# A change to a kernel

A Trainium2 kernel in raw Bass. Each change is traced through the code before it is run; then its result is given, and at the end why.

## The inputs

From the reference program:

~~~python
kernel_name = 'mk_hybrid_d1_jaxref_r4_8c7cec'
~~~

The reference program's inputs, by name, type and shape:

~~~text
L0_attn_a_x: float32 [4, 1024, 256]
L0_attn_a_Wd_q_w: float32 [256, 128]
L0_attn_a_Wd_q_b: float32 [128]
L0_attn_a_Wu_q_w: float32 [128, 256]
L0_attn_a_Wu_q_b: float32 [256]
L0_attn_a_Wq_r_w: float32 [128, 256]
L0_attn_a_Wq_r_b: float32 [256]
L0_attn_a_Wk_r_w: float32 [256, 256]
L0_attn_a_Wk_r_b: float32 [256]
L0_attn_a_Wd_kv_w: float32 [256, 128]
L0_attn_a_Wd_kv_b: float32 [128]
L0_attn_a_Wu_k_w: float32 [128, 256]
L0_attn_a_Wu_k_b: float32 [256]
L0_attn_a_Wu_v_w: float32 [128, 256]
L0_attn_a_Wu_v_b: float32 [256]
L0_attn_a_Wo_w: float32 [256, 256]
L0_attn_a_Wo_b: float32 [256]
L0_attn_b_W_x: float32 [256, 256]
L0_attn_b_W_z: float32 [256, 256]
L0_attn_b_W_params: float32 [96, 256]
L0_attn_b_conv_w: float32 [256, 1, 4]
L0_attn_b_W_dt: float32 [256, 64]
L0_attn_b_b_dt: float32 [256]
L0_attn_b_A_log: float32 [256, 16]
L0_attn_b_D_param: float32 [256]
L0_attn_b_W_out: float32 [256, 256]
L0_ffn_W_fc: float32 [1024, 256]
L0_ffn_W_proj: float32 [256, 1024]
~~~

## The kernel

This version passes the check below. Parts that the changes do not touch are left out, as marked.

~~~python
import numpy as np
from contextlib import ExitStack
import concourse.bass as bass
from concourse import mybir
F32 = mybir.dt.float32
BF16 = mybir.dt.bfloat16
I32 = mybir.dt.int32
ALU = mybir.AluOpType
ACT = mybir.ActivationFunctionType
AX_X = mybir.AxisListType.X
P = 128
B, S, D = 4, 1024, 256
T = B * S
TW = 512
NT = T // TW
TPB = S // TW
DC = D // P
# ... lines 18 to 23 left out
FF = 4 * D
FC = FF // P
BLOCKS = TW // P
R = 64
NS = 16
TAPS = 4
# ... lines 30 to 33 left out
SROWS = len(Q_PARTS) * HD
MROWS = SROWS + 3
# ... lines 36 to 70 left out
class Mem:
# ... lines 72 to 74 left out
    def sb(self, name, shape, dt=F32, side=None):
        return self.ctx.enter_context(self.nc.sbuf_tensor(name, shape, dt, side=side))
    def bank(self, name):
        return self.ctx.enter_context(self.nc.psum_tensor(name, [P, TW], F32))
    def sem(self, name):
        sem = self.ctx.enter_context(self.nc.semaphore(name))
# ... lines 81 to 91 left out
def project(nc, io, x, vT, split_scr, begun):
    SIDES = 2
    with ExitStack() as ctx:
# ... lines 95 to 149 left out
        def _(sp):
            def load_x(t):
                if t >= 2:
                    sp.wait_ge(norm.scaled, BLOCKS * (t - 1))
                sp.dma_start(x[:, BLOCKS * t:BLOCKS * t + BLOCKS], x_dram[t]).then_inc(x_in[t % 2], 16)
# ... lines 155 to 220 left out
        def _(pe):
# ... lines 222 to 226 left out
            def latent(t, u):
# ... lines 228 to 231 left out
                for k in range(DC):
                    mm = nc.tensor.matmul(lat_bank[:], (wdq, wdkv)[u][:, k], xn[:, t % 2, k], start=(k == 0), stop=(k == DC - 1))
                mm.then_inc(proj_ready, 1)
            def rotary(t, side):
                for c in range(DC):
                    cols = slice(c * P, (c + 1) * P)
                    if side == 1:
                        if t:
                            pe.wait_ge(rotated, (t - 1) * SIDES * ROTS + ROTS + 2 * c + 2)
                        for k in range(DC):
                            mm = nc.tensor.matmul(rot_bank[c], wkr[:, k, cols], xn[:, t % 2, k],
                                                  start=(k == 0), stop=(k == DC - 1))
                    else:
                        pe.wait_ge(latent_kept, t * 2 + 2)
                        pe.wait_ge(rotated, t * SIDES * ROTS + 2 * c + 2)
                        mm = nc.tensor.matmul(rot_bank[c], wq[:, 1, cols], ct[:, 0], start=True, stop=True)
                    mm.then_inc(proj_ready, 1)
            def compact(t, side):
                for c in range(DC):
# ... lines 251 to 253 left out
                    mm = nc.tensor.matmul(comp_bank[c], wkc[:, cols] if side == 1 else wq[:, 0, cols], ct[:, side],
                                          start=True, stop=True)
                    mm.then_inc(proj_ready, 1)
            def values(t):
                pe.wait_ge(latent_kept, t * 2 + 1)
                pe.wait_ge(norm.kept, t * DC + DC)
                for pair in range(2):
                    for j in range(2):
                        tok = slice((2 * pair + j) * P, (2 * pair + j + 1) * P)
                        mm = nc.tensor.matmul(tr_bank[pair][:, j * D:(j + 1) * D], ct[:, 1, tok], wv[:], start=True, stop=True)
                    mm.then_inc(proj_ready, 1)
# ... lines 265 to 278 left out
            for c in range(DC):
                mm = nc.tensor.matmul(bias_bank[:, 0:D], bv_wide[:, c], wo[:, c], start=(c == 0), stop=(c == DC - 1))
            mm.then_inc(bias_made, 1)
            pe.wait_ge(stack_in, 2 * STACK_LOAD)
            for n in range(PAIRS):
# ... lines 284 to 290 left out
                for kh in range(2):
                    mm = nc.tensor.matmul(max_banks[n % 2][:, kh], begun["qs0"][0:SROWS, half, j, qt * P:(qt + 1) * P],
                                          begun["ks0"][0:SROWS, j, kh * TW:(kh + 1) * TW], start=True, stop=True)
                mm.then_inc(unit_ready, 1)
# ... lines 295 to 299 left out
        def _(act):
            nc.scalar.preload_act_table_set("natural_log_exp_and_others")
# ... lines 302 to 324 left out
            norm.guess(nc, act, 0)
            norm.scale(nc, act, 0, 0)
            norm.guess(nc, act, 1)
            keep_xn(0)
            act.wait_ge(consts_in, CONSTS)
            for t in range(NT):
# ... lines 331 to 342 left out
                if t + 2 < NT:
                    norm.guess(nc, act, t + 2)
# ... lines 345 to 445 left out
def attend(nc, io, x, vT, split_scr, begun, o_scr, recip_scr, early, done_with):
# ... lines 447 to 452 left out
    with ExitStack() as ctx:
# ... lines 454 to 466 left out
        score_bank = [m.ctx.enter_context(nc.psum_tensor(f"score_bank{i}", [P, 2, TW], F32)) for i in range(2)]
# ... lines 468 to 591 left out
        def _(pe):
# ... lines 593 to 605 left out
            def scores(g, r, s, pair):
                pe.wait_ge(probs_ready, g * 2 * STEPS + 2 * s + pair + 1)
                qh, kt = s // QT, s % QT
                for j in (2 * pair, 2 * pair + 1):
                    mm = nc.tensor.matmul(score_bank[pair][:, j % 2], ks[r][0:MROWS, j, kt * P:(kt + 1) * P],
                                          qs[r][0:MROWS, qh, j, :], start=True, stop=True)
                mm.then_inc(scores_ready, 1)
# ... lines 613 to 640 left out
            def pv(g, r, s):
# ... lines 642 to 648 left out
                for j in range(G):
                    mm = nc.tensor.matmul(o_bank[32 * j:32 * j + 32, :], vg[r][:, kt, j], probs[:, s % 2, j],
                                          start=(kt == 0), stop=(kt == QT - 1))
                mm.then_inc(pv_done, 1)
# ... lines 653 to 711 left out
class TokenNorm:
    def __init__(self, m, x, ident, tag, scaled_x=None):
        self.x, self.ident = x, ident
        self.stats, self.moments = m.sb("stats" + tag, [P, BLOCKS, 6]), m.sb("moments" + tag, [P, BLOCKS, 2])
        self.log_var, self.guess_rs, self.step, self.rs, self.neg_mean = (
            m.sb(n + tag, [P, BLOCKS]) for n in ("log_var", "guess_rs", "step", "rs", "neg_mean"))
        self.eps_col = m.sb("eps_col" + tag, [P, 1])
        self.scaled_x = m.sb("scaled_x" + tag, [P, BLOCKS, D]) if scaled_x is None else scaled_x
# ... lines 720 to 724 left out
    def statistics(self, nc, dve, k, t):
        if k:
            dve.wait_ge(self.guessed, 2 * k)
        for b in range(BLOCKS):
            nc.vector.bn_stats(self.stats[:, b], self.x[:, BLOCKS * t + b]).then_inc(self.counted, 1)
        for b in range(BLOCKS):
            dve.wait_ge(self.counted, BLOCKS * k + b + 1)
            nc.vector.bn_aggr(self.moments[:, b], self.stats[:, b]).then_inc(self.moments_made, 1)
    def guess(self, nc, act, k):
        if k:
            act.wait_ge(self.factors, k)
        else:
            act.wait_ge(self.set, 1)
        act.wait_ge(self.moments_made, BLOCKS * k + BLOCKS)
        nc.scalar.activation(self.log_var[:], self.moments[:, :, 1], ACT.Ln, bias=self.eps_col[:]).then_inc(self.guessed, 1)
        act.wait_ge(self.guessed, 2 * k + 1)
        nc.scalar.activation(self.guess_rs[:], self.log_var[:], ACT.Exp, scale=-0.5).then_inc(self.guessed, 1)
    def finish(self, nc, dve, k):
# ... lines 743 to 749 left out
        if k:
            dve.wait_ge(self.scaled, BLOCKS * k)
# ... lines 752 to 756 left out
    def scale(self, nc, act, k, t):
# ... lines 758 to 760 left out
        for b in range(BLOCKS):
            nc.scalar.activation(self.scaled_x[:, b], self.x[:, BLOCKS * t + b], ACT.Identity, bias=self.neg_mean[:, b:b + 1],
                                 scale=self.rs[:, b:b + 1]).then_inc(self.scaled, 1)
    def turn(self, nc, pe, k, banks):
        for b in range(BLOCKS):
            pe.wait_ge(self.scaled, BLOCKS * k + b + 1)
            for c in range(DC):
                mm = nc.tensor.transpose(banks[c][:, b * P:(b + 1) * P], self.scaled_x[:, b, c * P:(c + 1) * P], self.ident[:])
                if b == BLOCKS - 1:
                    mm.then_inc(self.turned, 1)
# ... lines 771 to 774 left out
def merge_heads(nc, io, x, o_scr, recip_scr, early, xn, ident, more_loads):
    with ExitStack() as ctx:
# ... lines 777 to 786 left out
        more_in, ident_in = m.sem("more_in_mh"), m.sem("ident_in_mh")
# ... lines 788 to 795 left out
        def _(sp):
# ... lines 797 to 807 left out
            for dst, src in more_loads:
                sp.dma_start(dst, src).then_inc(more_in, 16)
            sp.wait_ge(more_in, 16 * len(more_loads))
        @block.tensor
        def _(pe):
# ... lines 813 to 821 left out
            def project(t):
# ... lines 823 to 825 left out
                for b in range(BLOCKS):
                    for k in range(DC):
                        mm = nc.tensor.matmul(out_bank[t % 2][b // 2][:, b % 2 * D:(b % 2 + 1) * D],
                                              o_n[:, t % 2, k, b * P:(b + 1) * P], wo[:, k],
                                              start=(k == 0), stop=(k == DC - 1))
                    if b % 2:
                        mm.then_inc(out_ready, 1)
            spread_tile(0)
            for t in range(NT):
                if t + 1 < NT:
                    spread_tile(t + 1)
                if t == NT - 1:
                    pe.wait_ge(ident_in, 16)
                    norm.turn(nc, pe, 0, turn_bank)
                project(t)
        @block.gpsimd
        def _(pool):
            norm.start_pool(nc)
        @block.scalar
        def _(act):
            norm.guess(nc, act, 0)
            norm.scale(nc, act, 0, 0)
            norm.keep(nc, act, 0, turn_bank, lambda c: xn[:, 0, c])
        @block.vector
        def _(dve):
            def divide(t):
                if t >= LOADED:
                    dve.wait_ge(heads_in[t % LOADED], 16 * DC * (t // LOADED))
                if t >= 2:
                    dve.wait_ge(out_ready, DC * (t - 1))
                for c in range(DC):
                    dve.wait_ge(spread, DC * t + c + 1)
                    nc.vector.tensor_tensor(o_n[:, t % 2, c], o_in[:, t % LOADED, c], spread_bank[c][:], ALU.mult)\
                        .then_inc(divided, 1)
            def add(t):
                for i in range(2):
                    dve.wait_ge(out_ready, 2 * t + i + 1)
                    part = x[:, BLOCKS * t + 2 * i:BLOCKS * t + 2 * i + 2]
                    nc.vector.tensor_tensor(part, out_bank[t % 2][i][:].rearrange("p (j d) -> p j d", d=D), part, ALU.add)\
                        .then_inc(x_new, 1)
            divide(0)
            dve.wait_ge(sums_in, 16)
            split_recips(nc, dve, sums, recip_parts, recip_split)
            for t in range(NT):
                if t + 1 < NT:
                    divide(t + 1)
                if t == 3:
                    dve.wait_ge(x_new, 2)
                    norm.statistics(nc, dve, 0, 0)
                if t == 5:
                    norm.finish(nc, dve, 0)
                add(t)
def feed_weights(m, io, tag):
    wfc, wpr, xn = m.sb("wfc" + tag, [P, DC, FF]), m.sb("wpr" + tag, [P, FC, D]), m.sb("xn" + tag, [P, 2, DC, TW])
    return wfc, wpr, xn, [(wfc[:], io["W_fcT"].rearrange("(c p) f -> p c f", p=P)),
                          (wpr[:], io["W_projT"].rearrange("(f p) d -> p f d", p=P))]
BC = 6
SPLIT = 8
XN = 3
def first_scan_tile(m):
# ... lines 886 to 892 stand in the diff
    begun["bc_in"] = [m.sem(f"bc_in{i}") for i in range(BC)]
    begun["xn_out"], begun["xn_in"] = [m.sem(f"xn_out{i}") for i in range(2)], [m.sem(f"xn_in{i}") for i in range(XN)]
    begun["pads_out"] = m.sem("pads_out")
    return begun
def xn_tile(xn_scr, t):
    return xn_scr[t // TPB, :, :, TAPS - 1 + t % TPB * TW:TAPS - 1 + (t % TPB + 1) * TW]
def load_xn(sp, xn, xn_scr, t, xn_out, xn_in):
    sp.wait_ge(xn_out[t % 2], 16 * (t // 2 + 1))
    if t % TPB:
        sp.wait_ge(xn_out[(t - 1) % 2], 16 * ((t - 1) // 2 + 1))
    sp.dma_start(xn[:, t % XN], xn_scr[t // TPB, :, :, t % TPB * TW:t % TPB * TW + TAPS - 1 + TW]).then_inc(xn_in[t % XN], 16)
def bc_rows(bc_scr, t, n):
    return bc_scr[t].rearrange("(g n) t -> n g t", n=NS)[n].partition_broadcast(P)
def feed_forward(nc, x, tag, given, ident, out=None, xn_first=None, io=None, xn_scan=None, xn_scr=None, more_loads=(), w=None,
                 begun=None, bc_scr=None):
    BANKS = 4
    HALVES = 2
    with ExitStack() as ctx:
        m = Mem(nc, ctx)
        wfc, wpr, xn = given
        relu = m.sb("relu" + tag, [P, 2, TW])
        hid = m.sb("hid" + tag, [P, FC, TW])
        count = m.sb("count" + tag, [P, BLOCKS, D])
        own = TokenNorm(m, x, ident, tag + "o")
        hid_bank = [m.bank(f"hid_bank{i}" + tag) for i in range(BANKS)]
        y_bank = [m.bank(f"y_bank{i}" + tag) for i in range(HALVES)]
        turn_bank = [m.bank(f"turn_bank{c}" + tag) for c in range(DC)]
        hid_ready, relu_ready, hid_kept, y_ready, fired, x_new = (
            m.sem(n + tag) for n in ("hid_ready", "relu_ready", "hid_kept", "y_ready", "fired", "x_new"))
        if out is not None:
            x_out = m.sb("x_out" + tag, [P, BLOCKS, D])
            sent = [m.sem(f"sent{i}" + tag) for i in range(HALVES)]
            out_tiles = out.rearrange("b (i j p) d -> (b i) p j d", j=BLOCKS, p=P)
        if begun is not None:
            (exp_a, decay_set, small_summed, consts_set, taps_set, diag_set, bc_out_done, par_made, par_kept, u_made, u_kept,
             dt_made, split, soft_made, soft_step, one_made, bc_in, xn_out, xn_in, pads_out) = (begun[n] for n in (
                 "exp_a", "decay_set", "small_summed", "consts_set", "taps_set", "diag_set", "bc_out_done", "par_made",
                 "par_kept", "u_made", "u_kept", "dt_made", "split", "soft_made", "soft_step", "one_made", "bc_in",
                 "xn_out", "xn_in", "pads_out"))
            neg_a, a_col, is_small, not_small, a_den, a_rec = (w["decay"][:, i] for i in range(6))
            e_part, relu_part, log_part = (hid[:, 2 * i:2 * i + 2] for i in range(3))
            LOADS = 16 * len(more_loads)
# ... lines 935 to 941 stand in the diff
            return xn_first(c) if xn_first is not None and t == 0 else xn[:, t % 2, c]
        def y_of(b):
            return y_bank[b // 2][:, b % 2 * D:(b % 2 + 1) * D]
        @block.sync
        def _(sp):
            if begun is not None:
                for dst, src in more_loads:
                    sp.dma_start(dst, src).then_inc(more_in, 16)
                sp.wait_ge(consts_set, 1)
                for b in range(B):
                    sp.dma_start(xn_scr[b, :, :, 0:TAPS - 1], pads[:]).then_inc(pads_out, 16)
                sp.wait_ge(pads_out, 16 * B)
                for t in range(NT):
                    if t == NT - 1:
                        sp.wait_ge(par_kept, 1)
                        sp.dma_start(bc_scr[0], begun["par"][R:R + 2 * NS]).then_inc(bc_out_done, 16)
                        sp.wait_ge(bc_out_done, 16)
                        for n in range(BC):
                            sp.dma_start(begun["bc"][:, n], bc_rows(bc_scr, 0, n)).then_inc(bc_in[n], 16)
                    sp.wait_ge(forth.kept, DC * t + DC)
                    sp.dma_start(xn_tile(xn_scr, t), xn_out_sb[:, t % 2]).then_inc(xn_out[t % 2], 16)
                    if t < XN:
                        load_xn(sp, xn_scan, xn_scr, t, xn_out, xn_in)
# ... lines 965 to 972 stand in the diff
                for t in range(NT):
                    for i in range(HALVES):
                        sp.wait_ge(x_new, HALVES * t + i + 1)
                        sp.dma_start(out_tiles[t][:, 2 * i:2 * i + 2], x_out[:, 2 * i:2 * i + 2]).then_inc(sent[i], 16)
                for i in range(HALVES):
                    sp.wait_ge(sent[i], 16 * NT)
        @block.gpsimd
        def _(pool):
            own.start_pool(nc)
            if begun is not None:
                forth.start_pool(nc)
                nc.gpsimd.memset(pads[:], 0.0).then_inc(consts_set, 1)
                nc.gpsimd.memset(begun["ones"][:], 1.0).then_inc(consts_set, 1)
                pool.wait_ge(decay_set, 6)
                pool.wait_ge(more_in, LOADS)
                nc.gpsimd.tensor_tensor(begun["rec_diag"][:], ident[:].unsqueeze(1).to_broadcast([P, DC * NS, P]),
                                        a_rec.rearrange("p f n -> p (f n)").unsqueeze(2).to_broadcast([P, DC * NS, P]),
                                        ALU.mult).then_inc(diag_set, 1)
        @block.tensor
        def _(pe):
            def hidden(t, f):
                if t * FC + f >= BANKS:
                    pe.wait_ge(hid_kept, t * FC + f + 1 - BANKS)
                for c in range(DC):
                    mm = nc.tensor.matmul(hid_bank[f % BANKS][:], wfc[:, c, f * P:(f + 1) * P], xn_of(t, c),
                                          start=(c == 0), stop=(c == DC - 1))
                mm.then_inc(hid_ready, 1)
            def project(t, f, b):
                pe.wait_ge(hid_kept, t * FC + f + 1)
                if t and f == 0:
                    pe.wait_ge(fired, LIF_STEPS * (HALVES * (t - 1) + b // 2 + 1))
# ... lines 1004 to 1009 stand in the diff
                for f in range(FC):
                    hidden(t, f)
                    if f >= 3:
                        for b in (0, 2):
                            project(t, f - 3, b)
                    if f == FC - 2 and t and begun is not None:
                        pe.wait_ge(own.kept, DC * t)
                        forth.turn(nc, pe, t - 1, turn_bank)
                for f in range(FC - 3, FC):
                    for b in (0, 2):
                        project(t, f, b)
                if t + 1 < NT:
                    if t and begun is not None:
                        pe.wait_ge(forth.kept, DC * t)
# ... lines 1024 to 1051 stand in the diff
                nc.tensor.matmul(dt_banks[0][0:1, 0:1], begun["small_any"][:], begun["ones"][:], start=True, stop=True)\
                    .then_inc(small_summed, 1)
        @block.scalar
        def _(act):
            def keep_forth(t):
                if t >= 2:
                    act.wait_ge(xn_out[t % 2], 16 * (t // 2))
                forth.keep(nc, act, t, turn_bank, lambda c: xn_out_sb[:, t % 2, c])
            for t in range(NT):
                if begun is not None and t == NT - 1:
                    act.wait_ge(more_in, LOADS)
                    nc.scalar.activation(a_den, neg_a, ACT.Exp).then_inc(exp_a, 1)
                for f in range(FC):
                    act.wait_ge(hid_ready, t * FC + f + 1)
                    if t * FC + f >= 2:
                        act.wait_ge(hid_kept, t * FC + f - 1)
                    nc.scalar.activation(relu[:, f % 2], hid_bank[f % BANKS][:], ACT.Relu).then_inc(relu_ready, 1)
                    if begun is not None and t:
                        if f == 3:
                            forth.guess(nc, act, t - 1)
                        if f == 4:
                            forth.scale(nc, act, t - 1, t - 1)
                        if f == FC - 1:
                            keep_forth(t - 1)
                    if t + 1 < NT:
                        if f == 5:
                            own.guess(nc, act, t)
                        if f == 6:
                            own.scale(nc, act, t, t + 1)
                if t + 1 < NT:
                    own.keep(nc, act, t, turn_bank, lambda c: xn[:, (t + 1) % 2, c])
# ... lines 1083 to 1089 stand in the diff
                    nc.scalar.activation(relu_part[:, f], dt_banks[f][:], ACT.Relu, bias=w["b_dt"][:, f:f + 1])\
                        .then_inc(split, 1)
# ... lines 1092 to 1098 stand in the diff
                    act.wait_ge(split, 5 + f)
# ... lines 1100 to 1105 stand in the diff
                    nc.scalar.activation(begun["u0"][:, f], u_banks[f][:], ACT.Silu).then_inc(u_kept, 1)
                nc.scalar.preload_act_table_set("natural_log_exp_and_others")
                keep_forth(NT - 1)
        @block.vector
        def _(dve):
            def fire(t, i):
                seen = (t * HALVES + i) * LIF_STEPS
                n, y = count[:, 2 * i:2 * i + 2], y_bank[i][:].rearrange("p (j d) -> p j d", d=D)
                dve.wait_ge(y_ready, t * BLOCKS + 3 + i)
                nc.vector.tensor_scalar(n, y, THETA[0], None, ALU.is_gt).then_inc(fired, 1)
                for k in range(1, LIF_STEPS):
                    dve.wait_ge(fired, seen + k)
                    nc.vector.scalar_tensor_tensor(n, y, THETA[k], n, ALU.is_gt, ALU.add).then_inc(fired, 1)
                dve.wait_ge(fired, seen + LIF_STEPS)
                part = x[:, BLOCKS * t + 2 * i:BLOCKS * t + 2 * i + 2]
                if out is not None and t:
                    dve.wait_ge(sent[i], 16 * t)
                nc.vector.scalar_tensor_tensor(part if out is None else x_out[:, 2 * i:2 * i + 2], n, 1.0 / LIF_STEPS, part,
                                               ALU.mult, ALU.add).then_inc(x_new, 1)
            def make_taps(tap):
                dve.wait_ge(more_in, LOADS)
                nc.vector.tensor_tensor(w["wtap"][:, tap], w["wtap"][:, tap], w["wx"][:], ALU.mult).then_inc(taps_set, 1)
            def make_weights():
                for c in range(DC):
                    nc.vector.tensor_scalar(begun["d_diag"][:, c], ident[:], w["d_par"][:, c:c + 1], None, ALU.mult)\
                        .then_inc(taps_set, 1)
                dve.wait_ge(exp_a, 1)
                nc.vector.tensor_scalar(a_col, a_den, -1.0, None, ALU.mult).then_inc(decay_set, 1)
                dve.wait_ge(decay_set, 1)
                nc.vector.tensor_scalar(is_small, a_den, 1e-8, None, ALU.is_lt).then_inc(decay_set, 1)
                dve.wait_ge(decay_set, 2)
                nc.vector.tensor_scalar(not_small, is_small, -1.0, 1.0, ALU.mult, ALU.add).then_inc(decay_set, 1)
                dve.wait_ge(decay_set, 3)
                nc.vector.scalar_tensor_tensor(a_den, a_col, 1e-10, not_small, ALU.add, ALU.mult).then_inc(decay_set, 1)
                dve.wait_ge(decay_set, 4)
                nc.vector.tensor_tensor(a_den, a_den, is_small, ALU.add).then_inc(decay_set, 1)
                dve.wait_ge(decay_set, 5)
                nc.vector.reciprocal(a_rec, a_den).then_inc(decay_set, 1)
                nc.vector.tensor_copy(neg_a, is_small).then_inc(decay_set, 1)
                dve.wait_ge(decay_set, 7)
                nc.vector.tensor_reduce(begun["small_any"][:], neg_a.rearrange("p c n -> p (c n)"), AX_X, ALU.add)\
                    .then_inc(decay_set, 1)
            for t in range(NT):
                for f in range(FC):
                    dve.wait_ge(relu_ready, t * FC + f + 1)
                    nc.vector.scalar_tensor_tensor(hid[:, f], hid_bank[f % BANKS][:], 0.0, relu[:, f % 2],
                                                   ALU.max, ALU.mult).then_inc(hid_kept, 1)
                    if begun is not None and t:
                        if f == 2:
                            dve.wait_ge(x_new, HALVES * t)
                            forth.statistics(nc, dve, t - 1, t - 1)
                        if f == 3:
                            forth.finish(nc, dve, t - 1)
                    if t + 1 < NT:
                        if f == 4:
                            own.statistics(nc, dve, t, t + 1)
                        if f == 5:
                            own.finish(nc, dve, t)
                    if begun is not None and t == NT - 1 and f >= FC - TAPS:
                        make_taps(f - (FC - TAPS))
                if begun is not None and t == NT - 1:
# ... lines 1167 to 1169 left out
            if begun is not None:
                dve.wait_ge(x_new, HALVES * NT)
                forth.statistics(nc, dve, NT - 1, NT - 1)
                forth.finish(nc, dve, NT - 1)
                for f in range(DC):
                    bank = dt_banks[f][:]
                    dve.wait_ge(one_made, f + 1)
                    nc.vector.scalar_tensor_tensor(bank, bank, 1.0, e_part[:, f], ALU.subtract, ALU.subtract)\
# ... lines 1178 to 1180 left out
                    nc.vector.tensor_tensor(bank, log_part[:, f], bank, ALU.subtract).then_inc(soft_step, 1)
                    dve.wait_ge(soft_step, 2 * f + 2)
                    nc.vector.tensor_tensor(begun["dt"][:, 0, f], bank, relu_part[:, f], ALU.add).then_inc(soft_made, 1)
                dve.wait_ge(small_summed, 1)
                nc.vector.tensor_copy(begun["small_int"][:], dt_banks[0][0:1, 0:1]).then_inc(decay_set, 1)
def scan_weights(m, io):
    w = {n: m.sb(n + "_s", shape) for n, shape in (
        ("wx", [P, DC, D]), ("wz", [P, DC, D]), ("wout", [P, DC, D]), ("wpar", [P, DC, R + 2 * NS]), ("wdt", [R, D]),
        ("wtap", [P, TAPS, DC, D]), ("b_dt", [P, DC]), ("d_par", [P, DC]), ("ident", [P, P]), ("decay", [P, 6, DC, NS]))}
    loads = [(to, io[n].rearrange("(c p) n -> p c n", p=P)) for to, n in
             ((w["wx"][:], "W_xT"), (w["wz"][:], "W_zT"), (w["wout"][:], "W_outT"), (w["wpar"][:], "W_paramsT"),
              (w["decay"][:, 0], "A_log"))]
    loads += [(w["wdt"][:], io["W_dtT"]), (w["b_dt"][:], io["b_dt"]), (w["d_par"][:], io["D_param"])]
    loads += [(w["wtap"][:, :, c, :], io["conv"].partition_broadcast(P)) for c in range(DC)]
    return w, loads
def scan(nc, io, x, xn, xn_scr, w, begun, bc_scr, next_loads, xn_next):
    RING = 6
    OUTS = 5
# ... lines 1199 to 1202 left out
    with ExitStack() as ctx:
        m = Mem(nc, ctx)
        wz, wout, wtap, wpar, wdt, b_dt = (w[n] for n in ("wz", "wout", "wtap", "wpar", "wdt", "b_dt"))
        a_col, is_small = w["decay"][:, 1], w["decay"][:, 2]
        d_diag, rec_diag, ones, small_int, par, dt, bc = (begun[n] for n in (
            "d_diag", "rec_diag", "ones", "small_int", "par", "dt", "bc"))
        u = [begun["u0"], m.sb("u1", [P, DC, TW])]
        state = m.sb("state", [P, DC, NS])
        e_part, relu_part, log_part = (m.sb(n, [P, DC, TW]) for n in ("e_part", "relu_part", "log_part"))
# ... lines 1212 to 1216 left out
        norm = TokenNorm(m, x, w["ident"], "_nx", e_part[:].rearrange("p c (j d) -> p (c j) d", d=D))
# ... lines 1218 to 1222 left out
        par_made, par_kept, u_made, u_kept, dt_made, split, soft_made, soft_step, one_made = (begun[n] for n in (
            "par_made", "par_kept", "u_made", "u_kept", "dt_made", "split", "soft_made", "soft_step", "one_made"))
        xn_out, xn_in = begun["xn_out"], begun["xn_in"]
# ... lines 1226 to 1232 left out
        def xn_of(t, c, back=0):
            return xn[:, t % XN, c, TAPS - 1 - back:TAPS - 1 - back + TW]
        def x_of(t, i):
            return x[:, BLOCKS * t + 2 * i:BLOCKS * t + 2 * i + 2]
# ... lines 1237 to 1245 left out
        def _(sp):
            def bc_out(t):
                sp.wait_ge(par_kept, t + 1)
                sp.dma_start(bc_scr[t], par[R:R + 2 * NS]).then_inc(bc_out_done, 16)
            for t in range(NT):
                sp.wait_ge(bc_out_done, 16 * (t + 1))
                for n in range(NS):
                    g = t * NS + n
                    if n == 8 and t and t + 2 < NT:
                        sp.wait_ge(z_made, DC * t)
                        load_xn(sp, xn, xn_scr, t + 2, xn_out, xn_in)
                    if n == 12 and t + 1 < NT:
                        bc_out(t + 1)
                    if t == NT - 1 and n == 2:
                        sp.wait_ge(u_made, DC * NT)
                        sp.wait_ge(taps_set, TAPS + DC)
                        for dst, src in next_loads:
                            sp.dma_start(dst, src).then_inc(next_in, 16)
                    if g >= BC:
                        sp.wait_ge(*weighted_by(g - BC))
                        sp.dma_start(bc[:, g % BC], bc_rows(bc_scr, t, n)).then_inc(bc_in[g % BC], 16)
            sp.wait_ge(next_in, 16 * len(next_loads))
        @block.gpsimd
        def _(pool):
            norm.start_pool(nc)
            def make_input(g):
                t = g // NS
                pool.wait_ge(bc_in[g % BC], 16 * (g // BC) + 16)
# ... lines 1274 to 1279 left out
                nc.gpsimd.tensor_tensor(ring[:, g % RING], u[t % 2][:], bc[:, g % BC, 0:1].to_broadcast([P, DC, TW]),
                                        ALU.mult).then_inc(inputs, 1)
            def weigh(g):
# ... lines 1283 to 1285 left out
                nc.gpsimd.tensor_tensor(outs[:, g % OUTS], ring[:, g % RING],
                                        bc[:, g % BC, 1:2].to_broadcast([P, DC, TW]), ALU.mult).then_inc(weighted, 1)
# ... lines 1288 to 1295 left out
        def _(pe):
            def product(bank, pairs, done):
                for k, (to, x) in enumerate(pairs):
                    mm = nc.tensor.matmul(bank, to, x, start=(k == 0), stop=(k == len(pairs) - 1))
                mm.then_inc(done, 1)
            def parameters(t):
                pe.wait_ge(xn_in[t % XN], 16 * (t // XN + 1))
                if t > TPB:
                    pe.wait_ge(x_new, 2 * (t - TPB) - 1)
                elif t == TPB:
                    pe.wait_ge(soft_made, DC * t)
                product(w0[0:R + 2 * NS], [(wpar[:, c], xn_of(t, c)) for c in range(DC)], par_made)
            def u_taps(t, f, taps, bank):
                for tap in taps:
                    for c in range(DC):
                        mm = nc.tensor.matmul(bank, wtap[:, tap, c, f * P:(f + 1) * P], xn_of(t, c, TAPS - 1 - tap),
                                              start=(tap == 0 and c == 0), stop=(tap == TAPS - 1 and c == DC - 1))
                if taps[-1] == TAPS - 1:
                    mm.then_inc(u_made, 1)
            def step_size(t, f, bank):
                product(bank, [(wdt[:, f * P:(f + 1) * P], par[0:R])], dt_made)
            def z_half(t, f, bank):
                product(bank, [(wz[:, c, f * P:(f + 1) * P], xn_of(t, c)) for c in range(DC)], z_made)
            def out(t, i, bank):
                pe.wait_ge(gated, DC * t + DC)
                for b in (2 * i, 2 * i + 1):
                    for f in range(DC):
                        mm = nc.tensor.matmul(bank[:, b % 2 * D:(b % 2 + 1) * D], gy[:, f, b * P:(b + 1) * P], wout[:, f],
                                              start=(f == 0), stop=(f == DC - 1))
                mm.then_inc(out_made, 1)
            def unit_sum(g):
# ... lines 1327 to 1330 left out
                for f in range(DC):
                    mm = nc.tensor.matmul(y_bank[f][:], rec_diag[:, f * NS + n], outs[:, g % OUTS, f],
# ... lines 1333 to 1336 left out
                mm.then_inc(summed, 1)
            pe.wait_ge(diag_set, 1)
            pe.wait_ge(u_kept, DC)
            for t in range(NT):
                more = t + 1 < NT
                for n in range(NS):
# ... lines 1343 to 1345 left out
                    if more:
                        if n == 3:
                            parameters(t + 1)
# ... lines 1349 to 1353 left out
                        if n == 5:
                            pe.wait_ge(par_kept, t + 2)
# ... lines 1356 to 1358 left out
                            u_taps(t + 1, 0, (3,), w1[:])
                        if n == 8:
                            pe.wait_ge(split, SPLIT * (t + 1) + 2)
                            step_size(t + 1, 1, w0[:])
                        if n == 9:
                            pe.wait_ge(u_kept, DC * (t + 1) + 1)
                            u_taps(t + 1, 1, (0, 1), w1[:])
                        if n == 10:
                            u_taps(t + 1, 1, (2, 3), w1[:])
                    if n == 13:
                        if more:
                            pe.wait_ge(u_kept, DC * (t + 1) + DC)
                        else:
                            pe.wait_ge(norm.kept, DC)
                        z_half(t, 0, w1[:])
                    if n == 15:
                        pe.wait_ge(z_kept, DC * t + 1)
                        z_half(t, 1, w1[:])
                    if t and more and n == 15:
                        pe.wait_ge(soft_made, DC * (t + 2))
                        out(t - 1, 0, w0)
                    if not more and n == 5:
                        pe.wait_ge(x_new, 2 * (t - 1))
                        out(t - 1, 0, w0)
                    if not more and n == 6:
                        out(t - 1, 1, w1)
                    if not more and n == 10:
                        pe.wait_ge(x_new, 2 * t)
                        norm.turn(nc, pe, 0, (w0, w1))
                    if t * NS + n >= LAG:
                        unit_sum(t * NS + n - LAG)
            for g in range(UNITS - LAG, UNITS):
                unit_sum(g)
            pe.wait_ge(norm.kept, DC)
            out(NT - 1, 0, w0)
            out(NT - 1, 1, w1)
        @block.scalar
        def _(act):
            def keep_par(t):
                act.wait_ge(par_made, t + 1)
                if t:
                    act.wait_ge(bc_out_done, 16 * t)
                    act.wait_ge(dt_made, DC * t)
                nc.scalar.activation(par[:], w0[0:R + 2 * NS], ACT.Copy).then_inc(par_kept, 1)
            def silu_u(t, f, bank):
                act.wait_ge(u_made, DC * t + f + 1)
                if t >= 2:
                    act.wait_ge(summed, (t - 1) * NS)
                nc.scalar.activation(u[t % 2][:, f], bank, ACT.Silu).then_inc(u_kept, 1)
            def silu_z(t, f, bank):
                act.wait_ge(z_made, DC * t + f + 1)
                if t >= 2:
                    act.wait_ge(gated, DC * (t - 1))
                nc.scalar.activation(sz[:, t % 2, f], bank, ACT.Silu).then_inc(z_kept, 1)
            def exp_tables():
                nc.scalar.preload_act_table_set("natural_log_exp_and_others")
            def soft_split(t, f, bank):
                act.wait_ge(dt_made, DC * t + f + 1)
                if t:
                    act.wait_ge(soft_made, DC * t)
                nc.scalar.activation(e_part[:, f], bank, ACT.Abs, bias=b_dt[:, f:f + 1]).then_inc(split, 1)
                nc.scalar.activation(relu_part[:, f], bank, ACT.Relu, bias=b_dt[:, f:f + 1]).then_inc(split, 1)
            def soft_exp(t, f):
                act.wait_ge(split, SPLIT * t + 2 * f + 1)
                nc.scalar.activation(e_part[:, f], e_part[:, f], ACT.Exp, scale=-1.0).then_inc(split, 1)
            def soft_log(t):
                nc.scalar.preload_act_table_set("natural_log")
                for f in range(DC):
                    act.wait_ge(split, SPLIT * t + 5 + f)
                    nc.scalar.activation(log_part[:, f], e_part[:, f], ACT.Ln, bias=ones[:]).then_inc(split, 1)
            def soft_one(t, f, bank):
                act.wait_ge(split, SPLIT * t + 4)
                if f:
                    act.wait_ge(soft_made, DC * t + f)
                nc.scalar.activation(bank, e_part[:, f], ACT.Identity, bias=ones[:]).then_inc(one_made, 1)
            def make_decay(g):
                t, n = g // NS, g % NS
                for f in range(DC):
                    if n == 0:
                        act.wait_ge(soft_made, DC * t + f + 1)
                    if g >= 2:
                        act.wait_ge(scanned, DC * (g - 2) + f + 1)
                        if on_dve(g - 2):
                            act.wait_ge(*weighted_by(g - 2))
                            if (g - 2) // NS % TPB == 0:
                                act.wait_ge(state_kept, states_before(g - 2) + 1)
                    nc.scalar.activation(a_bank[g % 2][:, f], dt[:, t % 2, f], ACT.Exp, scale=a_col[:, f, n:n + 1])\
                        .then_inc(decays, 1)
            def keep_state(g):
                t, n = g // NS, g % NS
                if t % TPB == 0:
                    act.wait_ge(scanned, DC * g + DC)
                    if on_dve(g):
                        act.wait_ge(*weighted_by(g))
                    if t >= TPB:
                        act.wait_ge(scanned, DC * (g - NS) + DC)
                    h = a_bank[g % 2] if on_dve(g) else ring[:, g % RING]
                    nc.scalar.activation(state[:, :, n], h[:, :, TW - 1], ACT.Copy).then_inc(state_kept, 1)
            for t in range(NT):
                more = t + 1 < NT
                for n in range(NS):
                    g = t * NS + n
                    if g >= 2 and on_dve(g - 2):
                        keep_state(g - 2)
                    make_decay(g)
                    if g >= 2 and not on_dve(g - 2):
                        keep_state(g - 2)
                    if t and n == 0:
                        silu_z(t - 1, 1, w1[:])
                        exp_tables()
                    if more:
# ... lines 1470 to 1473 left out
                        if n == 8:
                            silu_u(t + 1, 0, w1[:])
                            exp_tables()
# ... lines 1477 to 1480 left out
                        if n == 10:
                            soft_log(t + 1)
                            exp_tables()
                        if n == 11:
                            soft_one(t + 1, 0, w0[:])
                        if n == 12:
                            silu_u(t + 1, 1, w1[:])
                            exp_tables()
                            soft_one(t + 1, 1, w0[:])
                    if not more:
                        if n == 6:
                            norm.guess(nc, act, 0)
# ... lines 1493 to 1497 left out
                    if n == 14:
                        silu_z(t, 0, w1[:])
                        exp_tables()
                    if not more and n == 15:
                        silu_z(t, 1, w1[:])
                        exp_tables()
# ... lines 1504 to 1506 left out
        def _(dve):
            def soft(t, f, bank):
                i = DC * t + f
                dve.wait_ge(one_made, i + 1)
                nc.vector.scalar_tensor_tensor(bank, bank, 1.0, e_part[:, f], ALU.subtract, ALU.subtract)\
# ... lines 1512 to 1514 left out
                nc.vector.tensor_tensor(bank, log_part[:, f], bank, ALU.subtract).then_inc(soft_step, 1)
# ... lines 1516 to 1518 left out
                nc.vector.tensor_tensor(dt[:, t % 2, f], bank, relu_part[:, f], ALU.add).then_inc(soft_made, 1)
# ... lines 1520 to 1554 left out
            def weigh(g):
# ... lines 1556 to 1558 left out
                nc.vector.tensor_tensor(outs[:, g % OUTS], a_bank[g % 2][:], bc[:, g % BC, 1:2].to_broadcast([P, DC, TW]),
# ... lines 1560 to 1602 left out
def lay_out(v):
# ... lines 1604 to 1614 left out
    out = {
# ... lines 1616 to 1624 left out
        "W_outT": mb("W_out").T, "conv": mb("conv_w").reshape(D, TAPS).T, "b_dt": cols(mb("b_dt")),
# ... lines 1626 to 1628 left out
def program(nc, io, out):
# ... lines 1630 to 1633 left out
    xn_scr = nc.dram_tensor("xn_scr", (B, P, DC, TAPS - 1 + S), F32, kind="Internal").ap()
    with ExitStack() as ctx:
# ... lines 1636 to 1643 left out
        with ExitStack() as second:
            m = Mem(nc, second)
            xn_scan = m.sb("xn_s", [P, XN, DC, TAPS - 1 + TW])
            w, loads = scan_weights(m, io)
            wpr_last = m.sb("wpr_f2", [P, FC, D])
            ident = w["ident"]
            with ExitStack() as feed:
# ... lines 1651 to 1654 left out
                feed_forward(nc, x, "_f1", given[:3], ident, io=io, xn_scan=xn_scan, xn_scr=xn_scr, more_loads=loads, w=w,
                             begun=begun, bc_scr=bc_scr)
            wfc_last = w["wtap"][:].rearrange("p k c d -> p (k c d)").rearrange("p (c f) -> p c f", c=DC)
            def xn_next(c):
                return xn_scan[:, (NT + 1) % XN, c, 0:TW]
            scan(nc, io, x, xn_scan, xn_scr, w, begun, bc_scr,
# ... lines 1661 to 1674 left out
~~~

## The check

Each version is built for the chip and then run in the instruction-level simulator with its race detector on. The run must end, and the outputs must be finite and agree with the reference within bounds. A version can fail by a data race, a semaphore race, a deadlock, NaN or inf, wrong values, a read of memory that it has not written, or a refusal by the build. The simulator fills memory that was never written with NaN and refuses most reads of bytes that still belong to an earlier tile.

## Change 1, to the kernel above

~~~diff
--- before.py
+++ after.py
@@ -886,7 +886,7 @@
     begun = {n: m.sb(n, shape, dt, side="right") for n, shape, dt in (
         ("d_diag", [P, DC, P], F32), ("rec_diag", [P, DC * NS, P], F32), ("ones", [P, 1], F32),
         ("small_any", [P, 1], F32), ("small_int", [1, 1], I32), ("par", [R + 2 * NS, TW], F32),
-        ("dt", [P, 2, DC, TW], F32), ("u0", [P, DC, TW], F32), ("bc", [P, BC, 2, TW], F32))}
+        ("dt", [P, 2, DC, TW], F32), ("u0", [P, DC, TW], F32), ("bc", [P, BC, 2, TW], F32), ("xn_out_sb", [P, 2, DC, TW], F32))}
     begun.update({n: m.sem(n + "_s") for n in (
         "exp_a", "decay_set", "small_summed", "consts_set", "taps_set", "diag_set", "bc_out_done", "par_made", "par_kept",
         "u_made", "u_kept", "dt_made", "split", "soft_made", "soft_step", "one_made")})
@@ -935,7 +935,7 @@
             par_bank, dt_banks, u_banks = hid_bank[0], hid_bank[1:3], (hid_bank[3], hid_bank[0])
             more_in = m.sem("more_in" + tag)
             forth = TokenNorm(m, x, ident, tag + "s")
-            xn_out_sb = m.sb("xn_out_sb", [P, 2, DC, TW])
+            xn_out_sb = begun["xn_out_sb"]
             pads = m.sb("pads", [P, DC, TAPS - 1])
         block = ctx.enter_context(nc.Block())
         def xn_of(t, c):
@@ -965,8 +965,6 @@
                 sp.wait_ge(more_in, LOADS)
                 for t in range(XN):
                     sp.wait_ge(xn_in[t], 16)
-                for t in (NT - 2, NT - 1):
-                    sp.wait_ge(xn_out[t % 2], 16 * (t // 2 + 1))
                 for n in range(BC):
                     sp.wait_ge(bc_in[n], 16)
             if out is not None:
@@ -1004,6 +1002,27 @@
                 mm = nc.tensor.matmul(y_of(b), hid[:, f, b * P:(b + 1) * P], wpr[:, f], start=(f == 0), stop=(f == FC - 1))
                 if f == FC - 1:
                     mm.then_inc(y_ready, 1)
+            def parameters():
+                pe.wait_ge(more_in, LOADS)
+                pe.wait_ge(xn_in[0], 16)
+                pe.wait_ge(hid_kept, NT * FC - BANKS + 1)
+                for c in range(DC):
+                    mm = nc.tensor.matmul(par_bank[0:R + 2 * NS], w["wpar"][:, c], xn_scan[:, 0, c, TAPS - 1:TAPS - 1 + TW],
+                                          start=(c == 0), stop=(c == DC - 1))
+                mm.then_inc(par_made, 1)
+            def step_sizes():
+                pe.wait_ge(par_kept, 1)
+                pe.wait_ge(hid_kept, NT * FC)
+                for f in range(DC):
+                    nc.tensor.matmul(dt_banks[f][:], w["wdt"][:, f * P:(f + 1) * P], begun["par"][0:R], start=True, stop=True)\
+                        .then_inc(dt_made, 1)
+            def scan_input(f):
+                for tap in range(TAPS):
+                    for c in range(DC):
+                        mm = nc.tensor.matmul(u_banks[f][:], w["wtap"][:, tap, c, f * P:(f + 1) * P],
+                                              xn_scan[:, 0, c, tap:tap + TW],
+                                              start=(tap == 0 and c == 0), stop=(tap == TAPS - 1 and c == DC - 1))
+                mm.then_inc(u_made, 1)
             for t in range(NT):
                 if t:
                     pe.wait_ge(own.kept, DC * t)
@@ -1024,28 +1043,18 @@
                     elif t:
                         pe.wait_ge(own.kept, DC * t)
                     own.turn(nc, pe, t, turn_bank)
+                last = begun is not None and t == NT - 1
+                if last:
+                    parameters()
                 for b in (1, 3):
                     for f in range(FC):
                         project(t, f, b)
+                    if last and b == 1:
+                        step_sizes()
             if begun is not None:
-                pe.wait_ge(more_in, LOADS)
-                pe.wait_ge(xn_in[0], 16)
-                for c in range(DC):
-                    mm = nc.tensor.matmul(par_bank[0:R + 2 * NS], w["wpar"][:, c], xn_scan[:, 0, c, TAPS - 1:TAPS - 1 + TW],
-                                          start=(c == 0), stop=(c == DC - 1))
-                mm.then_inc(par_made, 1)
-                pe.wait_ge(par_kept, 1)
-                for f in range(DC):
-                    nc.tensor.matmul(dt_banks[f][:], w["wdt"][:, f * P:(f + 1) * P], begun["par"][0:R], start=True, stop=True)\
-                        .then_inc(dt_made, 1)
                 pe.wait_ge(taps_set, TAPS + DC)
-                for f in range(DC):
-                    for tap in range(TAPS):
-                        for c in range(DC):
-                            mm = nc.tensor.matmul(u_banks[f][:], w["wtap"][:, tap, c, f * P:(f + 1) * P],
-                                                  xn_scan[:, 0, c, tap:tap + TW],
-                                                  start=(tap == 0 and c == 0), stop=(tap == TAPS - 1 and c == DC - 1))
-                    mm.then_inc(u_made, 1)
+                scan_input(0)
+                scan_input(1)
                 forth.turn(nc, pe, NT - 1, turn_bank)
                 pe.wait_ge(decay_set, 8)
                 pe.wait_ge(soft_made, DC)
@@ -1083,7 +1092,8 @@
             if begun is not None:
                 act.wait_ge(par_made, 1)
                 nc.scalar.activation(begun["par"][:], par_bank[0:R + 2 * NS], ACT.Copy).then_inc(par_kept, 1)
-                act.wait_ge(y_ready, NT * BLOCKS)
+                act.wait_ge(hid_kept, NT * FC)
+                act.wait_ge(y_ready, NT * BLOCKS - 2)
                 for f in range(DC):
                     act.wait_ge(dt_made, f + 1)
                     nc.scalar.activation(e_part[:, f], dt_banks[f][:], ACT.Abs, bias=w["b_dt"][:, f:f + 1]).then_inc(split, 1)
@@ -1092,7 +1102,6 @@
                 for f in range(DC):
                     act.wait_ge(split, 2 * f + 1)
                     nc.scalar.activation(e_part[:, f], e_part[:, f], ACT.Exp, scale=-1.0).then_inc(split, 1)
-                forth.guess(nc, act, NT - 1)
                 nc.scalar.preload_act_table_set("natural_log")
                 act.wait_ge(consts_set, 2)
                 for f in range(DC):
@@ -1100,6 +1109,8 @@
                     nc.scalar.activation(log_part[:, f], e_part[:, f], ACT.Ln, bias=begun["ones"][:]).then_inc(split, 1)
                 for f in range(DC):
                     nc.scalar.activation(dt_banks[f][:], e_part[:, f], ACT.Identity, bias=begun["ones"][:]).then_inc(one_made, 1)
+                nc.scalar.preload_act_table_set("natural_log_exp_and_others")
+                forth.guess(nc, act, NT - 1)
                 forth.scale(nc, act, NT - 1, NT - 1)
                 for f in range(DC):
                     act.wait_ge(u_made, f + 1)
~~~

### Trace

1. The hunks, in order.
- 886: `begun` gains `xn_out_sb` [P, 2, DC, TW] F32, side right, 2*2*512*4 = 8192 bytes per partition.
- 935: `xn_out_sb` in `feed_forward` becomes that buffer, and the local allocation goes.
- 965: SP loses its end-of-block waits on `xn_out` for t = 6 and 7.
- 1002: PE helpers `parameters`, `step_sizes` and `scan_input` touch `par_bank` = hid_bank[0], `dt_banks` = hid_bank[1:3], `u_banks` = hid_bank[3] and hid_bank[0], and `par_made`, `dt_made`, `u_made`.
- 1024: on the last tile `parameters()` runs before the b = 1 projection and `step_sizes()` between b = 1 and b = 3. The old block after the loop goes.
- 1083: ACT waits `hid_kept` 64, and its `y_ready` wait falls from NT*BLOCKS = 32 to 30.
- 1092 and 1100: `forth.guess(NT - 1)` moves behind the softplus steps, with a table preload before it.

2. Space. `feed_forward` peaks at the same total, since 8192 bytes only change side. During `scan` the total rises by 8192.
The printed buffers are x 32768, xn_s 12360, the weights 17440 and wpr_f2 8192, which make 70760 at most. `begun` is 1024 + 16384 + 12 + 2048 + 8192 + 4096 + 24576 = 56332, now 64524.
In `scan`, u1 is 4096, state 128 and the three parts 12288. By their indexing ring is 24576, outs 20480, sz 8192 and gy 4096. The norm adds about 212.
The sum is about 209350, against 224 − 16 KiB, about 208 KiB, from the Trainium skill's SBUF page. That leaves some 3.5 KB. Lines 1212-1216 and 1218-1222, which hold some of these allocations, are left out, so this closes only on what is printed, with a small remaining risk.

3. Removed `xn_out` waits: can `scan` read unwritten xn_scr, or reuse `xn_out_sb` too early? `load_xn(t)` waits `xn_out[t % 2]` at 16*(t//2+1) and, off a batch start, the previous tile too. For t = 7 it needs xn_out[1] ≥ 64 and xn_out[0] ≥ 64. Both semaphores live in `begun`, as does the source buffer now, so an in-flight store keeps its bytes. In `scan` the loads with t+2 = 3..7 cover every remaining tile. Within `feed_forward`, `keep_forth(7)` waits xn_out[1] ≥ 48 (stores 1, 3, 5), so slot 1 is free. Closed.

4. `parameters()` in the last tile. Is hid_bank[0] free? Its last tenant is unit 7*8+4 = 60. `pe.wait_ge(hid_kept, NT * FC - BANKS + 1)` is 61, which means unit 60 has been read by DVE. DVE itself waited `relu_ready` for that unit, so ACT has read it too.
The moving operand is `xn_scan[:, 0]`, guarded by `xn_in[0]` ≥ 16, loaded from tile 0 long before. The weights are guarded by `more_in` ≥ LOADS. Output 96 partitions by 512 fp32 is one bank. Closed.

5. `step_sizes()`. It waits `par_kept` 1 and `hid_kept` 64. Units 61 and 62 are the last in hid_bank[1] and [2], so both banks are free. Can this hang? ACT reaches its `par` copy after the last Relu and `keep_forth(6)`. That needs `forth.turn` of tile 6, issued at f == FC - 2, earlier in PE order than `parameters()`. DVE's `hid_kept` 64 needs only `relu_ready` 64 and work whose PE and ACT inputs are already issued. PE then proceeds. SP's `par_kept` wait at t = 7 is met by the same copy. No cycle appears in these lines; lines 1167-1169 are left out.

6. The weakened ACT wait. What does `y_ready` 30 establish? Seven tiles give 28. In the last tile the first increments come from b = 0 and b = 2, issued in `for f in range(FC - 3, FC): for b in (0, 2)`. So 30 means those two groups are finished. The third is b = 1 (31) and the fourth is b = 3 (32), which agrees with `fire` waiting `t * BLOCKS + 3 + i`.
The wait guards ACT's writes because `e_part, relu_part, log_part = (hid[:, 2 * i:2 * i + 2] for i in range(3))`. The scratch is hid[:, 0:6], and no hunk moves it.

7. Can the other waits stand in for the lost two counts? ACT's next line is `act.wait_ge(dt_made, f + 1)`. `dt_made` 1 comes from the first matmul of `step_sizes()`. The Trainium skill's TensorE page states that matmuls start and complete in program order, so `dt_made` 1 covers b = 1. It says nothing of b = 3, whose eight matmuls are issued after `step_sizes()`.
`hid_kept` 64 says DVE finished writing `hid`, not that PE finished reading it.

8. Followed to the access. After `dt_made` = 1, ACT runs `activation(e_part[:, 0], dt_banks[0][:], ACT.Abs, ...)`, which writes all 512 columns of hid[:, 0]. PE meanwhile goes from the second step-size matmul to `project(7, 0, 3)`, which reads `hid[:, 0, 384:512]` as its stationary operand. Then come hid[:, 1] to hid[:, 7].
ACT next writes `relu_part[:, 0]` = hid[:, 2], then hid[:, 1], hid[:, 3], and later hid[:, 4:6] as `log_part`. The pairs overlap on columns 384:512.
Does any wait lie between? `project(7, f, 3)` waits `hid_kept` and, for f = 0, `fired` for tile 6. Neither comes from ACT's later writes, and no ACT wait names b = 3. The write and read are therefore unordered. A late PE read would also take softplus scratch in place of hidden values.

9. Remaining places. `scan_input(1)` overwrites hid_bank[0] after `par_kept`, awaited in `step_sizes()`. `scan_input(0)` uses hid_bank[3], whose last unit 63 is covered by `hid_kept` 64.
The moved `forth.guess` has DVE's `forth.finish` waiting on it. Before the guess, ACT needs only `split` and its own steps, while DVE's `one_made` work comes after `finish`, so there is no cycle. Ln, Exp and Identity keep their `split` waits, and each `dt_banks` rewrite follows `split` values that imply both reads of the bank are done. Closed.

10. Weighing. The build seems to fit, with a modest margin and some unseen allocations. The moved buffer and dropped store waits hold. The deciding fault is ACT overwriting `hid` while the b = 3 projection still has it to read: `y_ready` 30 plus `dt_made` orders only b = 0, 2 and 1. The missing order holds on every schedule, so the race detector is expected to report it before any value comparison.

Verdict before the run: it fails with a data race (chance of passing: 4 in 100).

### Result

The version failed with a data race.

~~~text
RaceCondition: Single-core race (core 0)
WRITE(hid_f1) without proper synchronization with prior op READ(hid_f1) which is PE instruction #3895, but this WRITE is only synchronized with PE instructions through #3893.
Prior Instruction I-7166 :  PE Matmult wait:S[fired_f1]>=70 out=[dt.float32@y_bank1_f1_set+256:[[512, 128], [1, 256]]] in=[dt.float32@wpr_f1_set:[[2048, 128], [1, 256]], dt.float32@hid_f1_set+384:[[4096, 128], [1, 128]]] start_tensor_calc=True stop_tensor_calc=False tile_size=(128, 128) tile_position=(0, 0) 
Current Instruction I-7625 : ACT Activation wait:S[dt_made_s]>=1 out=[dt.float32@hid_f1_set:[[4096, 128], [1, 512]]] in=[dt.float32@hid_bank1_f1_set:[[512, 128], [1, 512]], dt.float32@b_dt_s_set:[[2, 128], [1, 1]], 1, 0] func=ActivationFunctionType.Abs  update:S[split_s]++1
~~~

## Trying a fix

Step 8 found it: I-7625, ACT's `Abs` into `hid[:, 0]` behind `dt_made_s` 1, meets PE #3895, I-7166, the f = 0 read at +384 of `project(7, 0, 3)`. PE is ordered only through #3893. The `y_ready` wait must count b = 3, so 32.

~~~diff
--- before.py
+++ after.py
@@ -1094,5 +1094,5 @@
                 nc.scalar.activation(begun["par"][:], par_bank[0:R + 2 * NS], ACT.Copy).then_inc(par_kept, 1)
                 act.wait_ge(hid_kept, NT * FC)
-                act.wait_ge(y_ready, NT * BLOCKS - 2)
+                act.wait_ge(y_ready, NT * BLOCKS)
                 for f in range(DC):
                     act.wait_ge(dt_made, f + 1)
~~~

The 32nd `y_ready` increment follows every projection read of `hid`, so all scratch writes come after it. PE needs only `par_kept`, `hid_kept` and tile 6's `fired` to get there, all supplied before or independently of this wait, so no cycle arises. The early parameter and step-size matmuls, moved buffer and dropped store waits stay. A second fault in `scan` or in left-out lines remains the risk, which is small. Chance of passing: 91 in 100.

The patched version passed the check.

The run confirms that awaiting `y_ready` 32 cures the race; the patched version was not run on a chip. It gives up the overlap of softplus with the b = 3 projection and keeps the other hunks, none of which was tested alone. No other printed place needs mending. The forecast's "PE needs only `par_kept`, `hid_kept` and tile 6's `fired`" is false: `parameters()` also waits `more_in` and `xn_in[0]`.

## Why change 1 failed

The deciding rule, that a semaphore must order ACT's scratch write after PE's last read of the same bytes, comes from the code and the message. The Trainium skill's architecture page calls unsynchronised access by two engines a real hazard, so a chip could compute wrong values (not run). Before the change, `act.wait_ge(y_ready, NT * BLOCKS)` and step sizes issued after all projections protected these lines.

The trace in hindsight. Steps 6 to 8 decided it, naming the very pair and the first overlapping write.

Step 2 is false at "the weights 17440": the shapes give 6144 + 768 + 1024 + 8192 + 16 + 512 + 768 = 17424, so "70760" is 70744 and the total is 209336. The space conclusion is unchanged.

Step 9 is false in two details. Before the moved guess ACT also waits for other engines, among them `act.wait_ge(consts_set, 2)`, which the two GpSimd memsets meet. The Identity writes to `dt_banks` have no `split` wait of their own and rely on the earlier Ln waits, the last of which is `split` ≥ 6. Neither detail touches the race.

Step 2 also rested on left-out allocations, step 5 on the left-out lines it names, and step 9's `forth.finish` wait on a left-out body. The first result settles that the build fits, but that run stopped at the race. The patched version keeps the other hunks and passed, so no second fault lay behind the first in the check.

To carry over. When a wait that releases a buffer for reuse as scratch is lowered or replaced, list every read of the old contents, and check that this wait or another one orders each of them before the first write over its bytes.
